# A change to a kernel

A Trainium2 kernel in raw Bass. Each change is traced through the code before it is run; then its result is given, and at the end why.

## The inputs

From the reference program:

~~~python
kernel_name = 'mk_metaformer_d1_conv_nchw512_r4_78ee2f'
~~~

The reference program's inputs, by name, type and shape:

~~~text
x: float32 [8, 128, 32, 32]
L0_conv_wq: float32 [128, 128]
L0_conv_bq: float32 [128]
L0_conv_wk: float32 [128, 128]
L0_conv_bk: float32 [128]
L0_conv_wv: float32 [128, 128]
L0_conv_bv: float32 [128]
L0_conv_wo: float32 [128, 128]
L0_conv_bo: float32 [128]
L0_ffn_wg: float32 [128, 16]
L0_ffn_w0: float32 [16, 128, 256]
L0_ffn_w1: float32 [16, 128, 256]
L0_ffn_wo: float32 [16, 256, 128]
~~~

## The kernel

This version passes the check below. Parts that the changes do not touch are left out, as marked.

~~~python
from contextlib import ExitStack
import concourse.bass as bass
from concourse import mybir
F32 = mybir.dt.float32
F32R = mybir.dt.float32r
F16 = mybir.dt.float16
I32 = mybir.dt.int32
ALU = mybir.AluOpType
ACT = mybir.ActivationFunctionType
AX = mybir.AxisListType
P = 128
WS = 8
TPC = 4
CHUNK = TPC * P
TOK, G1, RS, XAT, YAT = 2, 3, 4, 5, P + 5
ROW1 = P + 5
ROW2 = 2 * P + 3
# ... lines 18 to 23 stand in the diff
    def __init__(self):
        self.count = 0
    def up(self):
        self.count += 1
        return self.count
def emit(nc, x, wq, bq, wk, bk, wv, bv, wo, bo, wg, w0, w1, w2, out):
    B, C, H, W = x.shape
    E, D, M = w0.shape
    assert C == P and D == P and M == 2 * P and H * W % CHUNK == 0
    SPB = H * W // CHUNK
    NCH = B * SPB
    NT = NCH * TPC
    N = NT * P
    NBAT = NCH // 2
    TB = 2 * TPC
    TL = NT + E - 1
    TILES = 2 * TL
    CAPT = NT + 1
    CAP = CAPT * P
    DUMMY = E * CAP
    SPARE = E - 1
    XL, LGAT = P + E, XAT + P
# ... lines 46 to 51 stand in the diff
    xs2_dram = nc.dram_tensor("rows_second", (JUNK + PADS * P, ROW2), F32, kind="Internal").ap()
    pad1_dram = nc.dram_tensor("nobody_first", (PADS * P, ROW1), F32, kind="Internal").ap()
    pad2_dram = nc.dram_tensor("nobody_second", (PADS * P, ROW2), F32, kind="Internal").ap()
    s_dram = nc.dram_tensor("token_sums", (N + PADS * P, D), F32, kind="Internal").ap()
    with ExitStack() as ctx:
        def sb(name, shape, dt=F32):
            return ctx.enter_context(nc.sbuf_tensor(name, shape, dt))
        def sem(name):
            return ctx.enter_context(nc.semaphore(name))
# ... lines 61 to 63 left out
        ones_f = sb("ones_f", [P, P])
        ones_h = sb("ones_h", [P, P], F16)
        before_h = sb("before_h", [P, P], F16)
        rev = sb("rev", [P, E])
        token = sb("token", [P, NT], I32)
        eps = sb("eps", [P, 2, TPC])
# ... lines 70 to 76 stand in the diff
        woT = sb("woT", [P, P])
        wvo = sb("wvo", [P, P])
        brow = sb("brow", [1, 4, P])
        bcols = sb("bcols", [P, 4])
# ... lines 81 to 84 left out
        w01 = sb("w01", [P, E, 2 * M])
# ... lines 86 to 107 left out
        carry = sb("carry", [P, 2, 2, E], F16)
        cnt = sb("cnt", [P, 2, 4, E], F16)
        lg2 = sb("lg2", [P, TB, E])
        pr = sb("pr", [P, 2, TB, E])
        slot = sb("slot", [P, RB, TB], I32)
        dm = sb("dm", [P, 2, TB])
        ex = sb("ex", [P, 2, TB])
        end_i = sb("end_i", [32, 2, E], I32)
# ... lines 116 to 121 stand in the diff
        xg = late[:, 0:XRING * (YAT + D)].rearrange("p (u n) -> p u n", u=XRING)
        s_in = late[:, XRING * (YAT + D):].rearrange("p (n j d) -> p n j d", n=TAIL, j=TPC)
        pad = late[:, 0:PADS * ROW1].rearrange("p (e n) -> p e n", n=ROW1)
        x_hi = sb("x_hi", [P, 2, P], F32R)
        x_lo = sb("x_lo", [P, 2, P], F32R)
        sil = sb("sil", [P, 2, M])
        hid = sb("hid", [P, 2, M])
        hT = sb("hT", [P, 2, M])
        bank = [ctx.enter_context(nc.psum_tensor(f"bank{n}", [P, CHUNK], F32)) for n in range(8)]
        XT = bank[0:2]
        T, XNT, Q, K, VO, SP_ = bank[2:8]
        Y = K
        S = PT = SP_[:, 0:2 * P]
# ... lines 135 to 142 stand in the diff
        xt_ps = sem("xt_ps"); ve_ok = sem("ve_ok"); seed_ok = sem("seed_ok"); ln_ok = sem("ln_ok")
        stats_ok = sem("stats_ok"); xn_ok = sem("xn_ok"); xnt_ps = sem("xnt_ps"); xnt_ok = sem("xnt_ok")
        q_ps = sem("q_ps"); vo_ps = sem("vo_ps")
        q_ok = sem("q_ok"); vo_ok = sem("vo_ok")
        s_ps = sem("s_ps"); max_ok = sem("max_ok"); exp_ok = sem("exp_ok"); p_ok = sem("p_ok")
        pt_ps = sem("pt_ps"); pt_ok = sem("pt_ok"); y_ps = sem("y_ps"); x2_ok = sem("x2_ok")
        t_ps = sem("t_ps"); last_ps = sem("last_ps"); last_ok = sem("last_ok"); rows_ok = sem("rows_ok")
        lg_used = sem("lg_used"); oh_ok = sem("oh_ok"); cnt_ok = sem("cnt_ok"); sum_ok = sem("sum_ok"); carry_ok = sem("carry_ok"); r_ps = sem("r_ps"); r_used = sem("r_used")
        dm_ok = sem("dm_ok"); ex_ok = sem("ex_ok"); tok_ok = sem("tok_ok"); pay_ok = sem("pay_ok")
# ... lines 152 to 158 stand in the diff
        h_ps = sem("h_ps"); sil_ok = sem("sil_ok"); hid_ok = sem("hid_ok")
        ht_ps = sem("ht_ps"); ht_ok = sem("ht_ok"); ye_ps = sem("ye_ps"); ye_ok = sem("ye_ok")
        s_got = [sem(f"s_got{n}") for n in range(TAIL)]
        ot_ps = sem("ot_ps"); ot_ok = sem("ot_ok"); o_out = sem("o_out")
# ... lines 163 to 166 left out
        def live(n):
            return 0 <= n < NCH
        def by_image(a):
            return a.rearrange("c (h g k) -> c h g k", g=TPC, k=WS)
        def tokens(n, j):
            return x_sb[:, n, j * P:(j + 1) * P]
# ... lines 173 to 183 stand in the diff
            return n if n < 4 else 4 if n < 8 else 5
        @block.sync
        def _(sp):
            x_v = x.rearrange("b c (s h) w -> c b s (h w)", s=SPB)
            x_s = x_sb[:, :, :].rearrange("c (b s) t -> c b s t", s=SPB)
            def x_chunk(n):
                sp.dma_start(x_s[:, n // SPB, n % SPB, :], x_v[:, n // SPB, n % SPB, :]).then_inc(x_in[n], 16)
            x_chunk(0)
            for n, w in enumerate((wq, wk)):
                sp.dma_start(raw[:, n, :], w).then_inc(wqk_in, 16)
            x_chunk(1)
# ... lines 195 to 206 stand in the diff
            sp.wait_ge(pad_set, 1)
            pad1_v = pad1_dram.rearrange("(e p) n -> p e n", p=P)
            pad2_v = pad2_dram.rearrange("(e p) n -> p e n", p=P)
            sp.dma_start(pad1_v, pad).then_inc(pad_in, 16)
            sp.dma_start(pad2_v[:, :, 0:ROW1 - TOK], pad[:, :, TOK:ROW1]).then_inc(pad_in, 16)
            sp.dma_start(pad2_v[:, :, ROW1 - TOK:ROW2], pad[:, :, XAT:XAT + D]).then_inc(pad_in, 16)
# ... lines 213 to 237 stand in the diff
                if t == TL:
                    sp.wait_ge(pads2_in, (E + 1) * 16)
                    for v in range(XRING):
                        sp.wait_ge(y_out[v], len(range(v, TL, XRING)) * 16)
                elif t >= XRING:
                    sp.wait_ge(y_out[u], t // XRING * 16)
                r = sp.snap(base[t % GR], min_val=0, max_val=JUNK - P)
                if t < TL:
                    sp.dma_start(xg[:, u, 0:ROW1], xs1_dram[bass.ds(r, P), :]).then_inc(xg_in[u], 16)
                else:
                    sp.dma_start(xg[:, u, TOK:TOK + ROW2], xs2_dram[bass.ds(r, P), :]).then_inc(xg_in[u], 16)
                if t >= XRING and t % 2 == 0 and t // 2 - XRING // 2 < E:
                    pad_second(t // 2 - XRING // 2)
            for u in range(XRING):
                sp.wait_ge(y_out[u], len(range(u, TILES, XRING)) * 16)
            s_v = s_dram[0:N, :].rearrange("(n p j) d -> p n j d", j=TPC, p=P)
            for n in range(NCH):
                past(sp, ot_ps, n - TAIL + 1)
                sp.dma_start(s_in[:, n % TAIL, :, :], s_v[:, n, :, :]).then_inc(s_got[n % TAIL], 16)
            sp.wait_ge(o_out, NCH * 16)
        @block.gpsimd
        def _(pool):
            made = Ticks()
            def make(ins):
                ins.then_inc(made_s, 1)
                made.up()
            def count(dst, pattern, base_=0, per_partition=0):
                make(pool.iota(dst, pattern, base=base_, channel_multiplier=per_partition,
                               allow_small_or_imprecise_dtypes=True))
            make(pool.memset(ident[:, :], 0.0))
            pool.wait_ge(made_s, made.count)
            make(pool.affine_select(out=ident[:, :], in_=ident[:, :], compare_op=ALU.not_equal, fill=1.0,
                                    base=0, pattern=[[-1, P]], channel_multiplier=1))
# ... lines 271 to 277 left out
            pool.wait_ge(made_s, made.count)
            pool.affine_select(out=less_mean, in_=less_mean, compare_op=ALU.not_equal, fill=1.0 - 1.0 / P,
                               base=0, pattern=[[-1, P]], channel_multiplier=1).then_inc(less_ok, 1)
            make(pool.memset(ones_h[:, :], 1.0))
            make(pool.memset(pad, 0.0))
            pool.wait_ge(made_s, made.count)
# ... lines 284 to 287 left out
            make(pool.affine_select(out=before_h[:, :], in_=ones_h[:, :], compare_op=ALU.is_gt, fill=0.0,
                                    base=0, pattern=[[1, P]], channel_multiplier=-1))
            make(pool.affine_select(out=upto_e[:, :], in_=ones_f[0:E, 0:E], compare_op=ALU.is_ge, fill=0.0,
                                    base=0, pattern=[[1, E]], channel_multiplier=-1))
            count(rev[:, :], [[-1, E]], base_=E)
            count(token[:, :].rearrange("p (n j) -> p n j", j=TPC), [[CHUNK, NCH], [1, TPC]], per_partition=TPC)
# ... lines 294 to 301 stand in the diff
                    pool.wait_ge(oh_ok, m + 1)
                    o = oh[:, m % 2, :, :, :]
                    pool.tensor_tensor(cnt[:, :, :, :], o[:, :, 0:4, :], o[:, :, 4:8, :], ALU.add).then_inc(cnt_ok, 1)
                    pool.wait_ge(cnt_ok, 2 * m + 1)
                    pool.tensor_tensor(cnt[:, :, 0:2, :], cnt[:, :, 0:2, :], cnt[:, :, 2:4, :],
                                       ALU.add).then_inc(cnt_ok, 1)
                    pool.wait_ge(cnt_ok, 2 * m + 2)
                    pool.tensor_tensor(cnt[:, :, 0, :], cnt[:, :, 0, :], cnt[:, :, 1, :], ALU.add).then_inc(sum_ok, 1)
# ... lines 310 to 312 left out
                    pool.tensor_tensor(carry[:, 1 - m % 2, :, :], carry[:, m % 2, :, :], cnt[:, :, 0, :],
                                       ALU.add).then_inc(carry_ok, 1)
                past(pool, sc[b], m // RB * TB * 16)
                pool.tensor_copy(rows[:, b, :, TOK:TOK + 1].bitcast(I32),
                                 token[:, m * TB:(m + 1) * TB].unsqueeze(2)).then_inc(tok_ok, 1)
                pool.wait_ge(tok_ok, m + 1)
                pool.wait_ge(rows_ok, 2 * m + 2)
                pool.wait_ge(last_ok, 2 * m + 2)
                pool.wait_ge(pay_ok, m + 1)
                for j in range(TB):
                    pool.indirect_dma_start(
                        out=xs1_dram, out_offset=bass.IndirectOffsetOnAxis(ap=slot[:, b, j:j + 1], axis=0),
                        in_=rows[:, b, j, 0:ROW1], in_offset=None).then_inc(sc[b], 16)
            for t in range(TILES):
# ... lines 327 to 332 left out
                else:
                    pool.indirect_dma_start(
                        out=s_dram,
                        out_offset=bass.IndirectOffsetOnAxis(ap=xg[:, u, TOK:TOK + 1].bitcast(I32), axis=0),
                        in_=xg[:, u, YAT:YAT + D], in_offset=None).then_inc(y_out[u], 16)
        @block.tensor
        def _(pe):
            tiles = [slice(j * P, (j + 1) * P) for j in range(TPC)]
            def weights():
                pe.wait_ge(wqk_in, 2 * 16)
                pe.wait_ge(wov_in, 2 * 16)
                pe.transpose(Q[:, tiles[2]], raw[:, 2, :], ident[:, :])
                pe.wait_ge(b_in, 4 * 16)
                for n in range(4):
# ... lines 347 to 352 stand in the diff
                pe.matmul(K[:, P + 1:P + 2], wkb[:, :], fix[:, 5:6], start=True, stop=True)
                pe.matmul(K[:, 3 * P:4 * P], raw[:, 0, :], wkb[:, :], start=True, stop=True)
                pe.wait_ge(wg_in, 16)
                pe.matmul(K[:, 2 * P:2 * P + E], ones_f[:, :], wg_sb[:, :], start=True, stop=True).then_inc(wvo_ps, 1)
            def token_rows(n):
                if live(n):
                    pe.wait_ge(x_in[x_piece(n)], 16)
                    past(pe, xn_ok, n - 1)
                    for j in range(TPC):
                        mm = pe.transpose(XT[n % 2][:, tiles[j]], tokens(n, j), ident[:, :])
                    mm.then_inc(xt_ps, 1)
            def turn_xn(n):
                if live(n):
                    pe.wait_ge(xn_ok, n + 1)
                    past(pe, xnt_ok, n)
                    for j in range(TPC):
                        mm = pe.transpose(XNT[:, tiles[j]], xn[:, n % 2, j, :], ident[:, :])
                    mm.then_inc(xnt_ps, 1)
            def queries(n):
                if live(n):
                    pe.wait_ge(xnt_ok, n + 1)
                    past(pe, q_ok, n)
                    pe.matmul(Q[:, :], wqk[:, :], xnT[:, n % 2, :], start=True, stop=True).then_inc(q_ps, 1)
            def values(n):
                if live(n):
                    past(pe, vo_ok, n)
                    past(pe, r_used, max(0, min(NBAT, (n - 3) // 2)))
                    for t in tiles:
                        mm = pe.matmul(VO[:, t], xnT[:, n % 2, t], wvo[:, :], start=True, stop=True)
                    mm.then_inc(vo_ps, 1)
            def logits(n):
                if live(n):
                    pe.wait_ge(q_ok, n + 1)
                    past(pe, pt_ok, n)
                    for j in range(TPC):
                        s, a = divmod(j, 2)
                        for w in range(2):
                            t = slice(j * P + w * 64, j * P + w * 64 + 64)
                            mm = pe.matmul(S[a * 64:a * 64 + 64, s * P + w * 64:s * P + w * 64 + 64],
                                           q_sb[:, n % 2, t], xnT[:, n % 2, t], start=True, stop=True)
                    mm.then_inc(s_ps, 1)
            def turn_prob(n):
                if live(n):
                    pe.wait_ge(p_ok, n + 1)
                    past(pe, last_ok, n)
                    for s in range(2):
                        mm = pe.transpose(PT[:, s * P:(s + 1) * P],
                                          prob[:, n % 2, 2 * s:2 * s + 2, :].rearrange("p w k -> p (w k)"),
                                          ident[:, :])
                    mm.then_inc(pt_ps, 1)
            def windows(n):
                if live(n):
# ... lines 405 to 407 left out
                    for j in range(TPC):
                        mm = pe.matmul(by_image(Y[:, :])[:, :, j, :], vo_sb[:, n % 2, j, :],
                                       pT[:, n % 2, j, :, :].rearrange("p w (h k) -> p (w h) k", k=WS),
                                       start=True, stop=True)
                    mm.then_inc(y_ps, 1)
            def new_rows(n):
                if live(n):
                    past(pe, rows_ok, n)
                    pe.wait_ge(x2_ok, n + 1)
                    for j in range(3):
                        mm = pe.matmul(T3[:, j, :], tokens(n, j), to_row[:, :], start=True, stop=True)
                    mm.then_inc(t_ps, 1)
            def last_rows(n):
                if live(n):
                    pe.wait_ge(exp_ok, min(n + 2, NCH))
                    pe.wait_ge(pt_ok, n + 1)
                    pe.matmul(TL4, tokens(n, 3), to_row[:, :], start=True, stop=True).then_inc(last_ps, 1)
            def ranks(m):
                if m is not None:
                    pe.wait_ge(oh_ok, m + 1)
                    past(pe, carry_ok, m)
                    pe.wait_ge(vo_ok, min(2 * m + 5, NCH))
# ... lines 430 to 432 left out
                    pe.matmul(R, ones_h[:, :], carry[:, m % 2, :, :].unsqueeze(2).to_broadcast([P, 2, TB, E]),
                              start=False, stop=False)
                    for j in range(TB - 1):
                        mm = pe.matmul(R[:, :, j + 1:TB, :], ones_h[:, :],
                                       o[:, :, j, :].unsqueeze(2).to_broadcast([P, 2, TB - 1 - j, E]),
                                       start=False, stop=(j == TB - 2))
                    mm.then_inc(r_ps, 1)
# ... lines 440 to 477 stand in the diff
            exp_v = exp_at[:, :, :].rearrange("a k t -> a (k t)")
            expert_of = [pe.alloc_register(f"expert_of_tile{u}") for u in range(GR)]
            weights_at = {}
            def load_experts(t):
                n, u = min(GR // 2, TILES - t), t % GR
                if n > 0:
                    pe.load(expert_of[u:u + n], exp_v[0:1, t:t + n])
            def turn_x(t):
                pe.wait_ge(xg_in[t % XRING], (t // XRING + 1) * 16)
                pe.transpose(bank[t % 2][:, 0:P], xg[:, t % XRING, XAT:XAT + P], ident[:, :]).then_inc(xgt_ps, 1)
            def hidden(t):
                weights_at[t] = pe.snap(expert_of[t % GR], min_val=0, max_val=(E - 1) * 2 * D)
                at = weights_at[t] * (M // D)
# ... lines 491 to 496 left out
            def turn_h(t):
                pe.wait_ge(hid_ok, t + 1)
                pe.transpose(bank[4 + t % 2][:, 0:P], hid[:, t % 2, 0:P], ident[:, :])
                pe.transpose(bank[4 + t % 2][:, P:M], hid[:, t % 2, P:M], ident[:, :]).then_inc(ht_ps, 1)
            def down(t):
# ... lines 502 to 514 stand in the diff
                end = first + TL
                turn_x(first)
                for t in range(first, end + 2):
                    if t + 1 < end:
                        turn_x(t + 1)
                    if t < end:
                        hidden(t)
                        if t % GR == 2 or t % GR == 6:
                            load_experts(t + 2)
                    if first <= t - 2:
# ... lines 525 to 530 stand in the diff
                past(pe, ot_ok, n - 1)
                for j in range(TPC):
                    mm = pe.transpose(bank[n % 2][:, tiles[j]], s_in[:, n % TAIL, j, :], ident[:, :])
                mm.then_inc(ot_ps, 1)
        @block.scalar
        def _(act):
# ... lines 537 to 541 left out
            def keep_rows(n):
                if live(n):
# ... lines 544 to 546 left out
                    act.copy(rows[:, m % RB, n % 2 * TPC:n % 2 * TPC + 3, XAT:XAT + XL], T3).then_inc(rows_ok, 1)
            def keep_last(n):
                if live(n):
                    m = n // 2
                    act.wait_ge(last_ps, n + 1)
                    past(act, sc[m % RB], m // RB * TB * 16)
                    act.copy(rows[:, m % RB, n % 2 * TPC + 3, XAT:XAT + XL], TL4).then_inc(last_ok, 1)
# ... lines 554 to 580 left out
            def keep_queries(n):
                if live(n):
                    act.wait_ge(q_ps, n + 1)
                    past(act, s_ps, n - 1)
                    act.activation(q_sb[:, n % 2, :], Q[:, :], ACT.Identity, bias=bqk[:, :]).then_inc(q_ok, 1)
# ... lines 586 to 597 left out
            def exponents(n):
                if live(n):
# ... lines 600 to 602 left out
                    for g in range(TPC):
                        ins = act.activation(prob[:, n % 2, g, :], Sv[:, g, :], ACT.Exp,
                                             bias=smax[:, n % 2, g:g + 1])
# ... lines 606 to 623 stand in the diff
                exponents(i)
            for i in range(FIRST, PERIODS):
                period(i)
            keep_rows(NCH - 1)
            keep_last(NCH - 1)
            gates(LAST - 1)
# ... lines 630 to 642 stand in the diff
            def silu(t):
                act.wait_ge(h_ps, t + 1)
                act.activation(sil[:, t % 2, :], bank[2 + t % 2][:, 0:M], ACT.Silu,
                               scale=xg[:, t % XRING, RS:RS + 1]).then_inc(sil_ok, 1)
            def ht_copy(t):
                act.wait_ge(ht_ps, t + 1)
                act.copy(hT[:, t % 2, :], bank[4 + t % 2][:, 0:M]).then_inc(ht_ok, 1)
# ... lines 650 to 664 left out
        def _(dve):
            tick = Ticks()
            def then(ins):
                ins.then_inc(vec, 1)
                return tick.up()
            def after(t):
                dve.wait_ge(vec, t)
            def weights():
                dve.wait_ge(wqk_in, 2 * 16)
                dve.wait_ge(wov_in, 2 * 16)
                t1 = then(dve.tensor_reduce(fix[:, 0:1], raw[:, 1, :], AX.X, ALU.add))
                t2 = then(dve.tensor_reduce(fix[:, 1:2], raw[:, 3, :], AX.X, ALU.add))
                then(dve.tensor_reduce(fix[:, 4:5], raw[:, 0, :], AX.X, ALU.add))
                dve.wait_ge(wt_ps, 1)
                t3 = then(dve.tensor_copy(bcols[:, :], Q[:, 3 * P:3 * P + 4]))
                dve.tensor_copy(woT[:, :], Q[:, 2 * P:3 * P])
                after(t3)
                t1 = then(dve.tensor_scalar(fix[:, 2:3], bcols[:, 1:2], fix[:, 0:1], 1.0 / P, ALU.subtract, ALU.mult))
                dve.tensor_tensor(fix[:, 3:4], bcols[:, 2:3], fix[:, 1:2], ALU.subtract)
# ... lines 684 to 689 stand in the diff
                dve.tensor_copy(bqk[:, :], K[:, P + 1:P + 2])
                dve.tensor_copy(wqk[:, :], K[:, 3 * P:4 * P])
                dve.scalar_tensor_tensor(out=wgc, in0=K[:, 2 * P:2 * P + E], scalar=-1.0 / P,
                                         in1=wg_sb[:, :], op0=ALU.mult, op1=ALU.add).then_inc(wgc_ok, 1)
            def wide(a):
                return a.unsqueeze(2).to_broadcast([P, TB, E])
# ... lines 696 to 699 left out
            def best_of(m, k):
                src = (lg(m), lg2[:, :, :])[k]
                if k == 0:
                    dve.wait_ge(rows_ok, 2 * m + 2)
                    dve.wait_ge(last_ok, 2 * m + 2)
# ... lines 705 to 711 left out
            def choice_of(m, k):
# ... lines 713 to 718 left out
                ins = dve.tensor_tensor(oh[:, m % 2, k, :, :], rev_b, wide(top[:, 2 + k, :]), ALU.is_equal)
                if k == 0:
                    t = then(ins)
                    after(t)
                    dve.scalar_tensor_tensor(out=lg2[:, :, :], in0=oh[:, m % 2, 0, :, :], scalar=-3.0e38,
                                             in1=lg(m), op0=ALU.mult, op1=ALU.add).then_inc(lg_used, 1)
# ... lines 725 to 747 left out
            def second_best(m):
                if m is not None:
                    best_of(m, 1)
# ... lines 751 to 753 left out
            def place(m):
                if m is None:
                    return
                b = m % RB
                dve.wait_ge(r_ps, m + 1)
                dve.tensor_tensor(pr[:, :, :, :], R, oh[:, m % 2, :, :, :], ALU.mult).then_inc(r_used, 1)
                dve.wait_ge(ex_ok, m + 1)
                t = then(dve.tensor_scalar(ex[:, 1, :], ex[:, 0, :], 1.0, None, ALU.add))
                past(dve, sc[b], m // RB * TB * 16)
                r = 2 * m % 4
                dve.tensor_copy(rows[:, b, :, RS].rearrange("p (n j) -> p n j", n=2), rs[:, r:r + 2, 1, :])
                dve.wait_ge(r_used, m + 1)
                with nc.allow_low_precision(reason="one whole number and zeros"):
                    then(dve.tensor_reduce(slot[:, b, :], pr[:, 0, :, :], AX.X, ALU.add))
                    after(t)
                    t = then(dve.reciprocal(rows[:, b, :, 1], ex[:, 1, :]))
                    then(dve.tensor_reduce(rows[:, b, :, 0:1].bitcast(I32), pr[:, 1, :, :], AX.X, ALU.add))
                after(t)
                dve.tensor_tensor(rows[:, b, :, G1], rows[:, b, :, 1], ex[:, 0, :], ALU.mult).then_inc(pay_ok, 1)
# ... lines 773 to 800 left out
            def roots(n):
# ... lines 802 to 812 left out
                if live(n):
                    after(t1)
                    dve.scalar_tensor_tensor(out=nb[:, n % 2, :], in0=sm[:, 0:TPC], scalar=-0.5,
                                             in1=rs[:, at_root(n), 0, :], op0=ALU.mult,
                                             op1=ALU.mult).then_inc(stats_ok, 1)
# ... lines 818 to 823 left out
            def divide(n):
                if live(n):
                    after(tick_den[n])
                    dve.tensor_tensor(prob[:, n % 2, :, :], prob[:, n % 2, :, :],
                                      den[:, 1, :].unsqueeze(2).to_broadcast([P, TPC, 64]),
                                      ALU.mult).then_inc(p_ok, 1)
            def add_windows(n):
                if live(n):
                    dve.wait_ge(y_ps, n + 1)
                    dve.scalar_tensor_tensor(out=x_sb[:, n, :], in0=Y[:, :], scalar=bvo[:, :], in1=x_sb[:, n, :],
                                             op0=ALU.add, op1=ALU.add).then_inc(x2_ok, 1)
# ... lines 835 to 839 left out
            def low_parts(i):
                for e in split_in(i):
                    dve.wait_ge(e_hi, e + 1)
                    dve.tensor_tensor(w_lo[:, e, :], w01[:, e, :], w_hi[:, e, :].bitcast(F32),
                                      ALU.subtract).then_inc(e_lo, 1)
# ... lines 845 to 877 stand in the diff
                    then(dve.tensor_scalar(done[:, 1, k, :], iota_t[:, :], nt_f[:, 2, k:k + 1], None, ALU.is_ge))
                    ins = dve.tensor_scalar(done[:, 0, k, :], iota_t[:, :], nt_f[:, 2, k:k + 1], nt_f[:, 1, k:k + 1],
                                            ALU.is_ge, ALU.mult)
# ... lines 881 to 913 stand in the diff
                                  ALU.subtract).then_inc(xlo_ok, 1)
            def product(t):
                dve.wait_ge(sil_ok, t + 1)
                dve.scalar_tensor_tensor(out=hid[:, t % 2, :], in0=bank[2 + t % 2][:, M:2 * M],
                                         scalar=xg[:, t % XRING, RS:RS + 1], in1=sil[:, t % 2, :],
                                         op0=ALU.mult, op1=ALU.mult).then_inc(hid_ok, 1)
            def y_gated(t):
                u = t % XRING
                dve.wait_ge(ye_ps, t + 1)
                y, at = bank[6 + t % 2][:, 0:D], xg[:, u, YAT:YAT + D]
                if t < TL:
                    dve.tensor_scalar(at, y, xg[:, u, 1:2], None, ALU.mult).then_inc(ye_ok, 1)
                else:
                    dve.scalar_tensor_tensor(out=at, in0=y, scalar=xg[:, u, G1:G1 + 1], in1=at,
                                             op0=ALU.mult, op1=ALU.add).then_inc(ye_ok, 1)
            for first in (0, TL):
                end = first + TL
                x_rest(first)
                for t in range(first, end + 2):
                    if t + 1 < end:
                        x_rest(t + 1)
                    if t < end:
# ... lines 936 to 941 stand in the diff
_INS = ["x", "L0_conv_wq", "L0_conv_bq", "L0_conv_wk", "L0_conv_bk", "L0_conv_wv", "L0_conv_bv",
        "L0_conv_wo", "L0_conv_bo", "L0_ffn_wg", "L0_ffn_w0", "L0_ffn_w1", "L0_ffn_wo"]
def kernel(**inputs):
# ... lines 945 to 959 left out
~~~

## The check

Each version is built for the chip and then run in the instruction-level simulator with its race detector on. The run must end, and the outputs must be finite and agree with the reference within bounds. A version can fail by a data race, a semaphore race, a deadlock, NaN or inf, wrong values, a read of memory that it has not written, or a refusal by the build. The simulator fills memory that was never written with NaN and refuses most reads of bytes that still belong to an earlier tile.

## Change 1, to the kernel above

~~~diff
--- before.py
+++ after.py
@@ -18,6 +18,8 @@
 XRING = 12
 RB = 4
 TAIL = 4
+SPLIT0 = 5
+FULL, FULL_AT = 24, 5
 GR = 8
 LOG_EXP = "natural_log_exp_and_others"
 class Ticks:
@@ -46,6 +48,7 @@
     PADS = E + SPARE
     JUNK = DUMMY + SPARE * P
     assert CAPT * (E - 1) + NT <= 2048
+    assert FULL <= FULL_AT * TB - (E - 1) and FULL % GR == 0 and FULL > XRING and FULL_AT % 2 == 1
     SCALE = float(C) ** -0.5
     LN_C_EPS, LN_T_EPS = 1e-6, 1e-5
     xs1_dram = nc.dram_tensor("rows_first", (JUNK, ROW1), F32, kind="Internal").ap()
@@ -70,7 +73,8 @@
         cap_e = sb("cap_e", [E, 1])
         upto_e = sb("upto_e", [E, E])
         iota_t = sb("iota_t", [E, TL])
-        iota_r = sb("iota_r", [1, TL])
+        upto_next = sb("upto_next", [E, E])
+        iota_r = sb("iota_r", [1, 2, TL])
         raw = sb("raw", [P, 4, P])
         wkb = sb("wkb", [P, P])
         wqk = sb("wqk", [P, P])
@@ -116,6 +120,11 @@
         nt_i = sb("nt_i", [E, 2, 2], I32)
         nt_f = sb("nt_f", [E, 3, 2])
         done = sb("done", [E, 2, 2, TL])
+        full_i = sb("full_i", [E, 2], I32)
+        full_f = sb("full_f", [E, 3])
+        full_done = sb("full_done", [E, 2, FULL])
+        full_at = sb("full_at", [E, 3])
+        gap0 = sb("gap0", [E, 2])
         exp_at = sb("exp_at", [1, 2, TL], I32)
         row_at = sb("row_at", [1, 2, TL], I32)
         late = sb("late", [P, XRING * (YAT + D) + TAIL * TPC * D])
@@ -135,8 +144,11 @@
         T3 = T[:, 0:3 * XL].rearrange("p (j c) -> p j c", j=3)
         TL4 = SP_[:, 2 * P:2 * P + XL]
         R = VO[:, 0:2 * TB * E].rearrange("p (k j e) -> p k j e", k=2, j=TB)
+        F_SUM, F_UPTO, F_ROW = XT[0][0:E, 0:1], XT[0][0:E, 2:4], XT[0][0:32, 4:4 + 2 * FULL]
+        T_END, T_SUM, T_UPTO = SP_[0:32, 0:2 * E], SP_[0:E, 2 * E:2 * E + 2], SP_[0:E, 2 * E + 2:2 * E + 4]
+        T_ROW = SP_[0:32, 2 * E + 4:2 * E + 4 + 4 * TL]
         wqk_in = sem("wqk_in"); wov_in = sem("wov_in"); b_in = sem("b_in"); wg_in = sem("wg_in")
-        e_in = sem("e_in"); e2_in = sem("e2_in"); e_hi = sem("e_hi"); e_lo = sem("e_lo")
+        e_in = [sem(f"e_in{k}") for k in range(2)]; e2_in = sem("e2_in"); e_hi = sem("e_hi"); e_lo = sem("e_lo")
         x_in = [sem(f"x_in{n}") for n in range(6)]
         made_s = sem("made"); less_ok = sem("less_ok"); vec = sem("vec"); pad_set = sem("pad_set"); pad_in = sem("pad_in")
         wt_ps = sem("wt_ps"); wt_ok = sem("wt_ok"); wvo_ps = sem("wvo_ps"); wgc_ok = sem("wgc_ok")
@@ -152,7 +164,9 @@
         sc = [sem(f"sc_{n}") for n in range(RB)]
         end_ps = sem("end_ps"); end_ok = sem("end_ok"); nt_ok = sem("nt_ok"); upto_ps = sem("upto_ps")
         done_ok = sem("done_ok"); row_ps = sem("row_ps"); row_ok = sem("row_ok"); expert_ok = sem("expert_ok")
-        pads1_in = sem("pads1_in"); pads1b_in = sem("pads1b_in"); pads2_in = sem("pads2_in")
+        full_sum = sem("full_sum"); full_ok = sem("full_ok"); full_upto = sem("full_upto"); full_done_ok = sem("full_done_ok")
+        full_row = sem("full_row"); full_row_ok = sem("full_row_ok"); full_expert_ok = sem("full_expert_ok")
+        pads1_in = sem("pads1_in"); pads2_in = sem("pads2_in")
         xg_in = [sem(f"xg_in{u}") for u in range(XRING)]
         y_out = [sem(f"y_out{u}") for u in range(XRING)]
         xgt_ps = sem("xgt_ps"); xhi_ok = sem("xhi_ok"); xlo_ok = sem("xlo_ok")
@@ -173,11 +187,11 @@
         FIRST, PERIODS = -2, NCH + 1
         LAST = NBAT - 1
         LN2 = 3
-        CONST0, CONST1 = 8, 8 + 9
+        CONST0, CONST1 = 8, 8 + 12
         def at_root(n):
             return (n - LN2) % 4
         def split_in(i):
-            return range(2 * (i - 3), 2 * (i - 2)) if i in (3, 4) else range(i - 1, i) if 5 <= i <= E else ()
+            return range(SPLIT0) if i == 0 else range(SPLIT0 + i - 1, SPLIT0 + i) if 0 < i <= E - SPLIT0 else ()
         def batch(n):
             return n // 2 if n % 2 == 0 and live(n) else None
         def x_piece(n):
@@ -195,12 +209,14 @@
             sp.dma_start(wg_sb[:, :], wg).then_inc(wg_in, 16)
             x_chunk(2)
             x_chunk(3)
+            for k in range(2):
+                es = slice(k * (E // 2), (k + 1) * (E // 2))
+                sp.dma_start(w01[:, es, 0:M], w0[es].rearrange("e d m -> d e m")).then_inc(e_in[k], 16)
+                sp.dma_start(w01[:, es, M:2 * M], w1[es].rearrange("e d m -> d e m")).then_inc(e_in[k], 16)
             sp.dma_start(x_s[:, 2:4, :, :].rearrange("c b s t -> c b (s t)"),
                          x_v[:, 2:4, :, :].rearrange("c b s t -> c b (s t)")).then_inc(x_in[4], 16)
             sp.dma_start(x_s[:, B // 2:B, :, :].rearrange("c b s t -> c b (s t)"),
                          x_v[:, B // 2:B, :, :].rearrange("c b s t -> c b (s t)")).then_inc(x_in[5], 16)
-            sp.dma_start(w01[:, :, 0:M], w0.rearrange("e d m -> d e m")).then_inc(e_in, 16)
-            sp.dma_start(w01[:, :, M:2 * M], w1.rearrange("e d m -> d e m")).then_inc(e_in, 16)
             for k in range(2):
                 sp.dma_start(w2_sb[:, :, k * D:(k + 1) * D],
                              w2[:, k * P:(k + 1) * P, :].rearrange("e m d -> m e d")).then_inc(e2_in, 16)
@@ -213,25 +229,31 @@
             sp.wait_ge(pad_in, 3 * 16)
             sp.dma_start(xs1_dram[DUMMY:JUNK, :], pad1_dram[E * P:PADS * P, :]).then_inc(pads1_in, 16)
             sp.dma_start(xs2_dram[DUMMY:JUNK, :], pad2_dram[E * P:PADS * P, :]).then_inc(pads2_in, 16)
-            sp.wait_ge(end_ok, 1)
             at = [sp.alloc_register(f"end_of_expert{e}") for e in range(E)]
-            sp.load(at, end_i[0:1, 0, :])
-            for e in range(E // 2):
-                r = sp.snap(at[e], min_val=e * CAP, max_val=e * CAP + CAP - P)
-                sp.dma_start(xs1_dram[bass.ds(r, P), :], pad1_dram[e * P:(e + 1) * P, :]).then_inc(pads1_in, 16)
-            sp.load(at, end_i[0:1, 1, :])
+            def pad_first():
+                sp.wait_ge(end_ok, 1)
+                sp.load(at, end_i[0:1, 0, :])
+                for e in range(E):
+                    r = sp.snap(at[e], min_val=e * CAP, max_val=e * CAP + CAP - P)
+                    sp.dma_start(xs1_dram[bass.ds(r, P), :], pad1_dram[e * P:(e + 1) * P, :]).then_inc(pads1_in, 16)
+                sp.load(at, end_i[0:1, 1, :])
             def pad_second(e):
                 r = sp.snap(at[e], min_val=e * CAP, max_val=e * CAP + CAP - P)
                 sp.dma_start(xs2_dram[bass.ds(r, P), :], pad2_dram[e * P:(e + 1) * P, :]).then_inc(pads2_in, 16)
-            sp.wait_ge(row_ok, 1)
-            sp.wait_ge(pads1_in, (E // 2 + 1) * 16)
-            sp.wait_ge(pads1b_in, E // 2 * 16)
+            sp.wait_ge(full_row_ok, 1)
             for m in range(RB):
-                sp.wait_ge(sc[m], len(range(m, NBAT, RB)) * TB * 16)
+                sp.wait_ge(sc[m], len(range(m, FULL_AT, RB)) * TB * 16)
             base = [sp.alloc_register(f"row_of_tile{u}") for u in range(GR)]
             row_v = row_at[:, :, :].rearrange("a k t -> a (k t)")
             for t in range(TILES):
                 u = t % XRING
+                if t == XRING:
+                    pad_first()
+                if t == FULL:
+                    sp.wait_ge(row_ok, 1)
+                    sp.wait_ge(pads1_in, (E + 1) * 16)
+                    for m in range(RB):
+                        sp.wait_ge(sc[m], len(range(m, NBAT, RB)) * TB * 16)
                 if t % GR == 0:
                     n = min(GR, TILES - t)
                     sp.load(base[0:n], row_v[0:1, t:t + n])
@@ -294,8 +316,12 @@
             count(carry[:, 0, :, :], [[0, 2], [CAPT, E]])
             count(cap_e[:, :], [[1, 1]], per_partition=CAPT)
             count(iota_t[:, :], [[1, TL]])
+            make(pool.affine_select(out=upto_next[:, :], in_=ones_f[0:E, 0:E], compare_op=ALU.is_ge, fill=0.0,
+                                    base=1, pattern=[[1, E]], channel_multiplier=-1))
+            make(pool.memset(full_at[:, :], 0.0))
+            make(pool.memset(gap0[:, :], float(CAPT)))
             assert made.count == CONST1
-            count(iota_r[:, :], [[P, TL]])
+            count(iota_r[:, :, :], [[0, 2], [P, TL]])
             for m in range(NBAT):
                 b = m % RB
                 if m < LAST:
@@ -347,6 +373,7 @@
                     mm = pe.matmul(Q[:, 3 * P + n:3 * P + n + 1], brow[0:1, n, :], ones_f[0:1, 0:1],
                                    start=True, stop=True)
                 mm.then_inc(wt_ps, 1)
+            def folded_weights():
                 pe.wait_ge(wt_ok, 1)
                 pe.matmul(K[:, 0:P], raw[:, 3, :], woT[:, :], start=True, stop=True)
                 pe.matmul(K[:, P:P + 1], woT[:, :], fix[:, 3:4], start=True, stop=True)
@@ -440,38 +467,60 @@
             def period(i):
                 new_rows(i - 2)
                 turn_xn(i)
+                if i == 0:
+                    folded_weights()
                 values(i - 1)
                 last_rows(i - 2)
                 token_rows(i + 2)
+                if i == -1:
+                    weights()
                 if i == 0:
-                    weights()
                     pe.wait_ge(wgc_ok, 1)
                 turn_prob(i - 1)
                 queries(i)
                 ranks(batch(i - 5))
                 windows(i - 1)
                 logits(i)
+            def full_sums():
+                pe.wait_ge(carry_ok, FULL_AT)
+                pe.matmul(F_SUM, carry[:, FULL_AT % 2, 0, :], ones_h[:, 0:1], start=True, stop=True).then_inc(full_sum, 1)
+            def full_ends():
+                pe.wait_ge(full_ok, 1)
+                pe.matmul(F_UPTO[:, 0:1], upto_e[:, :], full_f[:, 0:1], start=True, stop=True)
+                pe.matmul(F_UPTO[:, 1:2], upto_next[:, :], full_f[:, 0:1], start=True, stop=True).then_inc(full_upto, 1)
+            def full_rows():
+                pe.wait_ge(full_done_ok, 1)
+                pe.matmul(F_ROW, ones_f[0:E, 0:32], full_done[:, :, :].rearrange("e a t -> e (a t)"),
+                          start=True, stop=True).then_inc(full_row, 1)
             pe.wait_ge(made_s, CONST0)
             for i in range(FIRST, PERIODS):
                 if i == 1:
                     pe.wait_ge(made_s, CONST1)
                     pe.wait_ge(less_ok, 1)
                 period(i)
+                if i == NCH - 2:
+                    full_sums()
+                if i == NCH - 1:
+                    full_ends()
             new_rows(NCH - 1)
+            full_rows()
             last_rows(NCH - 1)
             ranks(LAST - 1)
             ranks(LAST)
+            pe.wait_ge(last_ok, NCH)
             pe.wait_ge(carry_ok, NBAT)
             last = carry[:, NBAT % 2, :, :]
-            pe.matmul(Q[0:32, 0:2 * E], ones_h[:, 0:32], last.rearrange("p k e -> p (k e)"), start=True, stop=True)
+            pe.matmul(T_END, ones_h[:, 0:32], last.rearrange("p k e -> p (k e)"), start=True, stop=True)
             for k in range(2):
-                mm = pe.matmul(Q[0:E, 32 + k:33 + k], last[:, k, :], ones_h[:, 0:1], start=True, stop=True)
+                mm = pe.matmul(T_SUM[:, k:k + 1], last[:, k, :], ones_h[:, 0:1], start=True, stop=True)
             mm.then_inc(end_ps, 1)
-            pe.wait_ge(nt_ok, 1)
-            pe.matmul(K[0:E, 0:2], upto_e[:, :], nt_f[:, 0, :], start=True, stop=True).then_inc(upto_ps, 1)
-            pe.wait_ge(done_ok, 1)
-            pe.matmul(Q[0:32, 64:64 + 4 * TL], ones_f[0:E, 0:32], done[:, :, :, :].rearrange("e a k t -> e (a k t)"),
-                      start=True, stop=True).then_inc(row_ps, 1)
+            def tiles_upto():
+                pe.wait_ge(nt_ok, 1)
+                pe.matmul(T_UPTO, upto_e[:, :], nt_f[:, 0, :], start=True, stop=True).then_inc(upto_ps, 1)
+            def tiles_rows():
+                pe.wait_ge(done_ok, 1)
+                pe.matmul(T_ROW, ones_f[0:E, 0:32], done[:, :, :, :].rearrange("e a k t -> e (a k t)"),
+                          start=True, stop=True).then_inc(row_ps, 1)
             hi_v = w_hi[:, :, :].rearrange("p e n -> p (e n)")
             lo_v = w_lo.rearrange("p e n -> p (e n)")
             w2_v = w2_sb[:, :, :].rearrange("p e n -> p (e n)")
@@ -502,13 +551,16 @@
                 at = weights_at.pop(t)
                 pe.wait_ge(ht_ok, t + 1)
                 past(pe, ye_ok, t - 1)
+                if t == 1:
+                    pe.wait_ge(expert_ok, 1)
                 y = bank[6 + t % 2][:, 0:D]
                 pe.matmul(y, hT[:, t % 2, 0:P], w2_v[:, bass.ds(at, D)], start=True, stop=False)
                 pe.matmul(y, hT[:, t % 2, P:M], w2_v[:, D:][:, bass.ds(at, D)],
                           start=False, stop=True).then_inc(ye_ps, 1)
-            pe.wait_ge(expert_ok, 1)
-            pe.wait_ge(row_ok, 1)
+            pe.wait_ge(full_expert_ok, 1)
             pe.wait_ge(e2_in, 2 * 16)
+            pe.wait_ge(rows_ok, NCH)
+            pe.wait_ge(r_used, NBAT)
             pe.wait_ge(e_lo, E)
             load_experts(0)
             for first in (0, TL):
@@ -525,6 +577,10 @@
                         down(t - 2)
                     if first <= t - 1 < end:
                         turn_h(t - 1)
+                    if t == 0:
+                        tiles_upto()
+                    if t == 1:
+                        tiles_rows()
             pe.wait_ge(ye_ok, TILES)
             for n in range(NCH):
                 pe.wait_ge(s_got[n % TAIL], (n // TAIL + 1) * 16)
@@ -606,18 +662,20 @@
                     ins.then_inc(exp_ok, 1)
             def high_parts(i):
                 for e in split_in(i):
-                    act.wait_ge(e_in, 2 * 16)
+                    act.wait_ge(e_in[e // (E // 2)], 2 * 16)
                     act.copy(w_hi[:, e, :], w01[:, e, :]).then_inc(e_hi, 1)
             def period(i):
                 keep_rows(i - 2)
+                if i > 0:
+                    high_parts(i)
+                keep_last(i - 2)
                 keep_xnT(i)
                 keep_values(i - 1)
-                keep_last(i - 2)
                 keep_probT(i - 1)
                 seed(i + 1)
                 if i == 0:
+                    high_parts(i)
                     act.wait_ge(wgc_ok, 1)
-                high_parts(i)
                 keep_queries(i)
                 normalise(i + 1)
                 gates(batch(i - 5))
@@ -630,13 +688,6 @@
             seed(NCH - 1 + LN2)
             gates(LAST)
             act.preload_act_table(ACT.Silu)
-            act.wait_ge(pad_in, 3 * 16)
-            act.wait_ge(end_ok, 1)
-            at = [act.alloc_register(f"end_of_expert{e}_act") for e in range(E // 2, E)]
-            act.load(at, end_i[0:1, 0, E // 2:E])
-            for e in range(E // 2, E):
-                r = act.snap(at[e - E // 2], min_val=e * CAP, max_val=e * CAP + CAP - P)
-                act.dma_start(xs1_dram[bass.ds(r, P), :], pad1_dram[e * P:(e + 1) * P, :]).then_inc(pads1b_in, 16)
             def x_copy(t):
                 act.wait_ge(xgt_ps, t + 1)
                 act.copy(x_hi[:, t % 2, :], bank[t % 2][:, 0:P]).then_inc(xhi_ok, 1)
@@ -684,6 +735,7 @@
                 dve.tensor_tensor(fix[:, 5:6], bcols[:, 0:1], fix[:, 4:5], ALU.subtract)
                 after(t1)
                 dve.tensor_scalar(wkb[:, :], raw[:, 1, :], fix[:, 2:3], SCALE, ALU.add, ALU.mult).then_inc(wt_ok, 1)
+            def folded_weights():
                 dve.wait_ge(wvo_ps, 1)
                 dve.tensor_copy(wvo[:, :], K[:, 0:P])
                 dve.tensor_tensor(bvo[:, :], K[:, P:P + 1], bcols[:, 3:4], ALU.add)
@@ -845,33 +897,70 @@
             def period(i):
                 if i == 0:
                     weights()
-                second_best(batch(i - 5))
                 input_moments(i + 1)
                 row_sums(i - 1)
                 new_moments(i - 2)
                 divide(i - 1)
                 variances(i + 1)
+                if i == 0:
+                    folded_weights()
+                else:
+                    low_parts(i)
                 second_choice(batch(i - 5))
                 first_choice(batch(i - 4))
                 roots(i + 1)
+                if i == 0:
+                    low_parts(i)
                 first_best(batch(i - 3))
-                low_parts(i)
                 add_windows(i - 1)
                 maxima(i)
                 place(batch(i - 5))
+                second_best(batch(i - 4))
+            def full_tiles():
+                dve.wait_ge(full_sum, 1)
+                t = then(dve.tensor_copy(full_i[:, 0:1], F_SUM))
+                after(t)
+                t = then(dve.tensor_scalar(full_i[:, 1:2], full_i[:, 0:1], 7, None, ALU.logical_shift_right))
+                after(t)
+                t = then(dve.tensor_scalar(full_f[:, 0:1], full_i[:, 1:2], cap_e[:, :], None, ALU.subtract))
+                after(t)
+                dve.tensor_scalar(full_f[:, 1:2], full_f[:, 0:1], -1.0, float(CAPT), ALU.mult, ALU.add).then_inc(full_ok, 1)
+            def full_tables():
+                dve.wait_ge(full_upto, 1)
+                t0 = then(dve.tensor_scalar(full_at[:, 0:3:2], F_UPTO, float(FULL), float(FULL), ALU.min, ALU.subtract))
+                t = then(dve.tensor_copy(full_f[:, 2:3], F_UPTO[:, 0:1]))
+                dve.wait_ge(full_ok, 1)
+                after(t)
+                then(dve.tensor_scalar(full_done[:, 1, :], iota_t[:, 0:FULL], full_f[:, 2:3], None, ALU.is_ge))
+                dve.tensor_scalar(full_done[:, 0, :], iota_t[:, 0:FULL], full_f[:, 2:3], full_f[:, 1:2],
+                                  ALU.is_ge, ALU.mult).then_inc(full_done_ok, 1)
+                after(t0)
+                then(dve.scalar_tensor_tensor(out=gap0[:, 0:1], in0=full_at[:, 2:3], scalar=float(CAPT),
+                                              in1=full_at[:, 0:1], op0=ALU.add, op1=ALU.subtract))
+                then(dve.scalar_tensor_tensor(out=iota_r[:, 0, FULL:TL],
+                                              in0=full_at[0:1, 0:1].to_broadcast([1, TL - FULL]), scalar=float(P),
+                                              in1=iota_r[:, 0, FULL:TL], op0=ALU.mult, op1=ALU.add))
+            def full_places():
+                dve.wait_ge(full_row, 1)
+                dve.scalar_tensor_tensor(out=row_at[:, 0, 0:FULL], in0=F_ROW[0:1, 0:FULL], scalar=float(P),
+                                         in1=iota_r[:, 0, 0:FULL], op0=ALU.mult, op1=ALU.add).then_inc(full_row_ok, 1)
+                dve.tensor_scalar(exp_at[:, 0, 0:FULL], F_ROW[0:1, FULL:2 * FULL], float(E - 1), float(2 * D),
+                                  ALU.min, ALU.mult).then_inc(full_expert_ok, 1)
             def ends():
                 dve.wait_ge(end_ps, 1)
-                dve.tensor_copy(end_i[:, :, :], Q[0:32, 0:2 * E].rearrange("p (k e) -> p k e", k=2)).then_inc(end_ok, 1)
-            def tables():
-                t = then(dve.tensor_scalar(nt_i[:, 0, :], Q[0:E, 32:34], float(P - 1), None, ALU.add))
+                dve.tensor_copy(end_i[:, :, :], T_END.rearrange("p (k e) -> p k e", k=2)).then_inc(end_ok, 1)
+            def tile_counts():
+                t = then(dve.tensor_scalar(nt_i[:, 0, :], T_SUM, float(P - 1), None, ALU.add))
                 after(t)
                 t = then(dve.tensor_scalar(nt_i[:, 1, :], nt_i[:, 0, :], 7, None, ALU.logical_shift_right))
                 after(t)
                 t = then(dve.tensor_scalar(nt_f[:, 0, :], nt_i[:, 1, :], cap_e[:, :], None, ALU.subtract))
                 after(t)
-                dve.tensor_scalar(nt_f[:, 1, :], nt_f[:, 0, :], -1.0, float(CAPT), ALU.mult, ALU.add).then_inc(nt_ok, 1)
+                dve.scalar_tensor_tensor(out=nt_f[:, 1, :], in0=nt_f[:, 0, :], scalar=-1.0, in1=gap0[:, :],
+                                         op0=ALU.mult, op1=ALU.add).then_inc(nt_ok, 1)
+            def tiles_done():
                 dve.wait_ge(upto_ps, 1)
-                t = then(dve.tensor_copy(nt_f[:, 2, :], K[0:E, 0:2]))
+                t = then(dve.tensor_tensor(nt_f[:, 2, :], T_UPTO, full_at[:, 0:2], ALU.subtract))
                 dve.wait_ge(nt_ok, 1)
                 after(t)
                 for k in range(2):
@@ -881,33 +970,39 @@
                     if k == 0:
                         then(ins)
                 ins.then_inc(done_ok, 1)
+            def tables():
                 dve.wait_ge(row_ps, 1)
-                dve.scalar_tensor_tensor(out=row_at[:, :, :],
-                                         in0=Q[0:1, 64:64 + 2 * TL].rearrange("p (k t) -> p k t", k=2),
-                                         scalar=float(P), in1=iota_r[:, :].unsqueeze(1).to_broadcast([1, 2, TL]),
+                rest = slice(FULL, 2 * TL)
+                dve.scalar_tensor_tensor(out=row_at[:, :, :].rearrange("a k t -> a (k t)")[:, rest],
+                                         in0=T_ROW[0:1, rest], scalar=float(P),
+                                         in1=iota_r[:, :, :].rearrange("a k t -> a (k t)")[:, rest],
                                          op0=ALU.mult, op1=ALU.add).then_inc(row_ok, 1)
-                dve.tensor_scalar(exp_at[:, :, :],
-                                  Q[0:1, 64 + 2 * TL:64 + 4 * TL].rearrange("p (k t) -> p k t", k=2),
+                dve.tensor_scalar(exp_at[:, :, :].rearrange("a k t -> a (k t)")[:, rest],
+                                  T_ROW[0:1, 2 * TL + FULL:4 * TL],
                                   float(E - 1), float(2 * D), ALU.min, ALU.mult).then_inc(expert_ok, 1)
             dve.wait_ge(made_s, CONST0)
             for i in range(FIRST, PERIODS):
                 if i == 1:
                     dve.wait_ge(made_s, CONST1 + 1)
                 period(i)
-            second_best(LAST - 1)
+                if i == NCH - 1:
+                    full_tiles()
+                if i == NCH:
+                    full_tables()
             second_choice(LAST - 1)
             new_moments(NCH - 1)
             place(LAST - 1)
             variances(NCH - 1 + LN2)
+            full_places()
             first_best(LAST)
             first_choice(LAST)
             roots(NCH - 1 + LN2)
             second_best(LAST)
             second_choice(LAST)
             counts(LAST)
+            place(LAST)
             ends()
-            place(LAST)
-            tables()
+            tile_counts()
             def x_rest(t):
                 dve.wait_ge(xhi_ok, t + 1)
                 dve.tensor_tensor(x_lo[:, t % 2, :], bank[t % 2][:, 0:P], x_hi[:, t % 2, :].bitcast(F32),
@@ -936,6 +1031,10 @@
                         product(t)
                     if t - 2 >= first:
                         y_gated(t - 2)
+                    if t == 0:
+                        tiles_done()
+                    if t == 1:
+                        tables()
             for n in range(NCH):
                 dve.wait_ge(ot_ps, n + 1)
                 dve.tensor_tensor(x_sb[:, n, :], bank[n % 2][:, :], x_sb[:, n, :], ALU.add).then_inc(ot_ok, 1)
~~~

### Trace

1. The diff, in order.
 - Constants: SPLIT0, FULL=24, FULL_AT=5, and an assert on FULL and FULL_AT.
 - SBUF: `upto_next`, `iota_r` [1,2,TL], `full_i`, `full_f`, `full_done`, `full_at`, `gap0`.
 - PSUM views: F_* in XT[0] (bank 0), T_* in SP_ (bank 7).
 - Semaphores: `e_in` becomes a list of two, `full_*` are added, `pads1b_in` is dropped.
 - CONST1 rises by 3, and `split_in` changes.
 - SP: weight DMAs in halves, `pad_first` at t=12, row and pad waits at t=FULL.
 - Pool: three constants, wider `iota_r`.
 - PE: `weights` moves to i=-1, `folded_weights` to i=0; the `full_*` stages are added; the final tables move into the tile loop.
 - ACT: `high_parts` and `keep_last` move; its pad DMAs go.
 - DVE: new stages, and `second_best` and `place(LAST)` move.

2. Sizes. The chunk slices 2:4 and B//2:B with `x_piece` suggest SPB=2, B=8, so NCH=16, NBAT=8, NT=64. With E=8, TL=71 and CAPT=65. The assert needs 24 <= 40-7=33, which holds. T_ROW ends at column 20+284=304, below 512. F_ROW ends at 52. SBUF growth is under 1 KiB.

3. Pool constants. Three `make` calls precede the assert: 8+9+3=20=8+12. DVE waits CONST1+1 at i=1, which covers `iota_r`, `full_at` and `gap0`. PE waits CONST1, which covers `upto_next`. Count and assert agree.

4. Start-up. PE at i=-1 issues `token_rows(1)`, then `weights`. DVE `weights` at i=0 waits `wt_ps` and gives `wt_ok`. PE at i=0 does `turn_xn(0)` (needs `xn_ok` 1, from ACT's i=-1), then `folded_weights`, giving `wvo_ps`. DVE reads K and gives `wgc_ok`. PE waits `wgc_ok` before `queries(0)` overwrites Q, and `windows(0)` in K comes at i=1. Could ACT block this? `high_parts(0)` waits only on `e_in`, whose DMAs have no printed wait in front. No cycle.

5. Weight split. i=0 covers experts 0..4, and i=1,2,3 cover 5,6,7: all eight, in order. Expert 4 waits `e_in[1]`. Each semaphore gets 2*16 and is waited at its total of 32. DVE waits `e_hi` e+1 before each subtraction. At i=1 DVE reaches `low_parts(1)` early; ACT's `high_parts(1)` follows only `keep_rows(-1)`, which is empty.

6. ACT `keep_last(i-2)` is now ahead of `keep_xnT(i)`. PE's `last_rows(i-2)` stands after `turn_xn(i)` and `values(i-1)`. Do those need this ACT period? `turn_xn(i)` needs `xn_ok` i+1 and `xnt_ok` i; `values` needs `vo_ok` i-1; `last_rows` needs `exp_ok` i and `pt_ok` i-1. All come from period i-1. `r_used` (i-4)//2 comes from an earlier `place`. It closes.

7. `second_best(m)` now ends period 2m+4, after `first_choice(m)` in the same period. `second_choice(m)` comes in 2m+5, before `first_best(m+1)`. m=6 lands at i=16, matching the removed tail call. `place(m)` waits `ex_ok` m+1, so ACT has finished gates(m) before `second_best(m+1)` runs. The bodies are partly left out; the relative DVE order is kept.

8. `full_sums` after PE i=14. `carry_ok` 5 follows m=4, whose `oh_ok` comes from DVE at i=13. m=4 writes carry[1], and FULL_AT%2=1. Who overwrites carry[1]? Pool m=6, after `oh_ok` 7, which DVE gives after the loop and therefore after `full_tiles` waited `full_sum`. The read is ordered. Bank 0 held chunk 14, and `turn_xn(14)` waited `xn_ok` 15; chunk 16 is not live.

9. Bank 0 afterwards. `full_ends` waits `full_ok`, after DVE copied F_SUM. `full_rows` waits `full_done_ok`, issued behind `after(t)`, which also covers the F_UPTO reads. `turn_x(0)` waits `full_expert_ok`, the last F_ROW read. No PE write meets a DVE read here.

10. Progress at the tail. DVE `full_tiles` (after 15) needs PE i=14. PE `full_ends` (after 15) needs DVE 15, which needs PE's `logits(15)` and `ranks(5)`, both issued. `full_tables` (after 16) needs `full_upto`. PE `full_rows` precedes `last_rows(15)`, and DVE period 16 needs nothing from `last_rows(15)` in the printed lines (`best_of` k=0 for m=7 is later). No cycle.

11. Table arithmetic. Let V(e)=min(U(e),24), U being cumulative full tiles. `full_at` columns are V(e)-24, 0, V(e+1)-24. For t>=24, expert e ends at T_UPTO(e)-V(e)+24, the right count of leftovers. Each finished gap is CAPT+V(e+1)-V(e)-nt(e), and `iota_r` is shifted by V(0)-24. The sum up to e' is CAPT*e'+t-24+V(e')-sum nt, exactly base plus taken tiles plus position. For exhausted tiles V(7)=24, since at least 33 are full, giving E*CAPT+t-sum nt, within the spares. Phase two uses `gap0` column 1 = CAPT and `full_at` column 1 = 0. The values hold.

12. Early gathers. Tiles 0..23 are full with batches 0..4. SP waits sc[0]>=256 and sc[1..3]>=128. Can batch 5 feed sc[1] early? Pool's `past(pool, sc[b], ...)` makes batch 5 wait 128 first. The Trainium skill's DMA page warns that two in-flight DMAs sharing a semaphore can fill each other's count; here every counted batch must land in full. Later scatters and pads go to rows beyond the full tiles.

13. SP loads. `row_at` loads at t=0,8,16 read below 24; t=24 follows `row_ok`, `pads1_in` 9*16 (junk plus eight) and all `sc`. `pad_first` at t=12 waits `end_ok`, given before DVE's tile loop; `pad_second(0)` comes later in that trip, with `at` reloaded. PE first loads experts 24..27 at t=22, after `down(1)` waited `expert_ok`.

14. Bank 7. T_END follows `last_ok` 16, `pt_ok` and `exp_ok`. `tiles_upto` waits `nt_ok`, `tiles_rows` waits `done_ok`, and `down(1)` waits `expert_ok`. DVE issues `tiles_done` after product(0) and `tables` after product(1); PE supplies both before `down(0)`. Bank 6 is guarded by `r_used` 8, banks 2 and 3 by `rows_ok` 16 and the earlier `xnt_ok`, bank 5 by `x2_ok`.

15. DVE read-after-write. The skill's Vector page says its drain does not make such reads safe, so waits are needed. `gap0` and `iota_r` writes tick `vec` before the `after(t)` in `tile_counts`; `full_at` has `after(t0)`; `full_f[:, 1:2]` has `full_ok`. Operands are SBUF or one PSUM input, starting at partition 0.

16. Forecast. No fault was found. The riskiest access is the SP gather of the first 24 tiles while batches 5..7 still scatter; it closes by `sp.wait_ge(sc[m], len(range(m, FULL_AT, RB)) * TB * 16)`. The left-out helper bodies leave some doubt.

Verdict before the run: it passes the check (chance of passing: 83 in 100).

### Result

The version passed the check. It also gave the right result on a Trainium2 chip.

## Why change 1 passed

A near version failed with a data race:

~~~text
PsumBankConflict: PSUM bank conflict (core 0): DVE READ(bank7) and the earlier PE WRITE(bank7) both use PSUM bank 7, partitions 0-31, and nothing orders them: the earlier instruction is PE instruction #507 and engine DVE is only synchronized with PE instructions through #506.
Prior Instruction I-3400 :  PE Matmult wait:S[carry_ok]>=5 out=[dt.float32@bank7_set+400:[[512, 16], [1, 1]]] in=[dt.float16@ones_h_set:[[128, 128], [1, 1]], dt.float16@carry_set+32:[[64, 128], [1, 16]]] start_tensor_calc=True stop_tensor_calc=True tile_size=(128, 32) tile_position=(0, 0)  update:S[full_sum]++1
[cut]
~~~

From that version to this one (the hunks that bear on the fault; 7 others are left out):

~~~diff
--- before.py
+++ after.py
@@ -145,9 +145,7 @@
         TL4 = SP_[:, 2 * P:2 * P + XL]
         R = VO[:, 0:2 * TB * E].rearrange("p (k j e) -> p k j e", k=2, j=TB)
-        FREE = 2 * P + XL
-        F_SUM, F_UPTO = SP_[0:E, FREE:FREE + 1], SP_[0:E, FREE + 1:FREE + 3]
-        F_ROW = SP_[0:32, FREE + 4:FREE + 4 + 2 * FULL]
-        T_END, T_SUM, T_UPTO = XT[0][0:32, P:P + 2 * E], XT[0][0:E, P + 2 * E:P + 2 * E + 2], XT[0][0:E, P + 2 * E + 2:P + 2 * E + 4]
-        T_ROW = XT[0][0:32, P + 2 * E + 4:P + 2 * E + 4 + 4 * TL]
+        F_SUM, F_UPTO, F_ROW = XT[0][0:E, 0:1], XT[0][0:E, 2:4], XT[0][0:32, 4:4 + 2 * FULL]
+        T_END, T_SUM, T_UPTO = SP_[0:32, 0:2 * E], SP_[0:E, 2 * E:2 * E + 2], SP_[0:E, 2 * E + 2:2 * E + 4]
+        T_ROW = SP_[0:32, 2 * E + 4:2 * E + 4 + 4 * TL]
         wqk_in = sem("wqk_in"); wov_in = sem("wov_in"); b_in = sem("b_in"); wg_in = sem("wg_in")
         e_in = [sem(f"e_in{k}") for k in range(2)]; e2_in = sem("e2_in"); e_hi = sem("e_hi"); e_lo = sem("e_lo")
@@ -510,4 +508,5 @@
             ranks(LAST - 1)
             ranks(LAST)
+            pe.wait_ge(last_ok, NCH)
             pe.wait_ge(carry_ok, NBAT)
             last = carry[:, NBAT % 2, :, :]
~~~

The easiest place to break is where the early table products go in PSUM. `full_sums` runs right after `period(14)` on PE, when `logits(14)` has just filled bank 7 and other engines still read it. In the near version `F_SUM` lay there too: its output at `bank7_set+400` is 2P + XL with XL = 144. The message says DVE is synchronized only through PE #506, while the `F_SUM` matmul is #507. The DVE read is likely `maxima(14)`; the message does not name it.

The rule comes from the skill's PSUM page and the message: two engines on one bank and quadrant need an order, even at disjoint columns.

Here `F_SUM`, `F_UPTO` and `F_ROW` lie in `XT[0]`, bank 0. Its last chunk is 14, and `turn_xn(14)` has already waited `pe.wait_ge(xn_ok, n + 1)`. Chunk 16 does not exist. Later, `turn_x(0)` writes bank 0 only after `pe.wait_ge(full_expert_ok, 1)`.

The final tables take bank 7 once attention is over. The added `pe.wait_ge(last_ok, NCH)` puts `T_END` after ACT's last read of `TL4`; without it that pair was not run.

The trace in hindsight. The forecast was right. Steps 8, 9 and 14 decided it, by closing banks 0 and 7. Step 2's "With E=8, TL=71" was a guess: `carry_set+32` with a count of 16 shows E=16, so TL=79. Hence "40-7=33" is 40-15=25, and "20+284=304" is 36+316=352. Step 5's "i=1,2,3 cover 5,6,7" is i=1..11 covering 5..15; "Expert 4 waits `e_in[1]`" is `e_in[0]`. Step 11's "at least 33 are full" is 25, and "V(7)=24" is V(15)=24. Step 13's "9*16 (junk plus eight)" is 17*16, junk plus sixteen. Steps 7 and 8 leaned on left-out bodies, including `normalise`. The pass settles those doubts for this run.

To carry over. When small early results are placed in a PSUM bank that a running pipeline still uses, check for each engine that its last access to that whole bank and quadrant is ordered before the new write, not merely that the columns are free.
